# A change to a kernel

A Trainium2 kernel in raw Bass. Each change is traced through the code before it is run; then its result is given, and at the end why.

## The inputs

From the reference program:

~~~python
kernel_name = 'mk_gnn_preln_d2_gnn_r32_e39a25'
~~~

The reference program's inputs, by name, type and shape:

~~~text
x: float32 [3125, 128]
src: int32 [103125]
dst: int32 [103125]
edge_attr_64: float32 [103125, 64]
L0_gnn_W1: float32 [128, 256]
L0_gnn_a_src1: float32 [256]
L0_gnn_a_dst1: float32 [256]
L0_gnn_b1: float32 [256]
L0_gnn_W2: float32 [256, 128]
L0_gnn_a_src2: float32 [128]
L0_gnn_a_dst2: float32 [128]
L0_gnn_b2: float32 [128]
L1_gnn_W: float32 [128, 128]
L1_gnn_att_src: float32 [128]
L1_gnn_att_dst: float32 [128]
L1_gnn_bias: float32 [128]
L1_gnn_We: float32 [64, 128]
L1_gnn_be: float32 [128]
~~~

## The kernel

This version passes the check below. Parts that the changes do not touch are left out, as marked.

~~~python
from collections import namedtuple
from contextlib import ExitStack
import concourse.bass as bass
from concourse import mybir
def gat_stack_kernel(nc, x, edges, apart, W1, a_src1, a_dst1, b1, W2, a_src2, a_dst2, b2,
                     W3, a_src3, a_dst3, b3, out):
    fp32, bf16 = mybir.dt.float32, mybir.dt.bfloat16
    i32, u8, fp8 = mybir.dt.int32, mybir.dt.uint8, mybir.dt.float8e3
    ALU, ACT, AX = mybir.AluOpType, mybir.ActivationFunctionType, mybir.AxisListType
    MAX_OVER_PARTITIONS = bass.bass_isa.ReduceOp.max
    N, D = x.shape
    E = edges.shape[0]
    H1 = W1.shape[1]
    KH = H1 // 128
    P = 125
    T = N // P
    WQ = 5
    NW = N // WQ
    WC = T * WQ
    WG = NW // P
    TW = P // WQ
    SLOTS = 256
    REAL = SLOTS - WQ
    KC = SLOTS // 128
    LANES = KC
    EP = E // P
    SAMPLE = 33
    NS = EP // SAMPLE
    CAP, HALVED = 31, 0.5
    CT = 5
    NC = T // CT
    CD = CT * P
    CW = CD // WQ
    RING = 8
    LEAD = 5
    HW = D + 1
    AW = D + 2
    EX = EP + T
    U = 10
    EPS, SLOPE = 1e-5, 0.2
    SPAN_LIMIT = 100.0
    UNIT = SPAN_LIMIT / HALVED
    BIG = 1e30
    LARGEST = 3.4028234663852886e38
    MAGIC = 12582912.0
    assert T * P == N and NW * WQ == N and WG * P == NW and EP * P == E and NS * SAMPLE == EP
    assert EX % U == 0 and WC == P
    SPLIT = (0, 16, 32, 48, 64, 80, 96, 112, P)
    JT = len(SPLIT) - 1
    NT = NC * JT
    WMAX = 16
    COLS = 128
    OH = COLS * WMAX * KC
    SCRATCH = 13960
    x_v = x.rearrange("(t p) f -> p t f", p=P)
    out_v = out.rearrange("(t p) f -> p t f", p=P)
    rest_d = nc.dram_tensor("count_rest", (P, T, N), fp32).ap()
    g_d = nc.dram_tensor("g_lines", (3, T * P), fp32).ap()
    ext_d = nc.dram_tensor("ext_lines", (5, 2 * P), fp32).ap()
    ctx = ExitStack()
    with ctx:
        def sb(name, shape, dt=fp32):
            return ctx.enter_context(nc.sbuf_tensor(name, shape, dt))
        def sem(name):
            return ctx.enter_context(nc.semaphore(name))
        C = sb("C", [P, NW * WC], fp8)
# ... lines 67 to 153 left out
        NSL = WG * SLOTS
# ... lines 155 to 176 left out
        raw = scratch[0:P, raw_at:raw_at + CT * HW].rearrange("p (t f) -> p t f", f=HW)
        agg = scratch[0:P, at:at + CT * D].rearrange("p (t f) -> p t f", f=D)
        at += CT * D
        gn = scratch[0:P, at:at + CT * D].rearrange("p (t f) -> p t f", f=D)
        at += CT * D
        featT = scratch[0:D, at:at + CD]
        at += CD
        h1T = scratch[:, at:at + KH * CD].rearrange("p (k n) -> p k n", k=KH)
        at += KH * CD
        side = scratch[0:P, at:at + CD]
        side_c = scratch[0:P, at + CD:at + 2 * CD]
        at += 2 * CD
        assert at <= 2 * OH and raw_at + CT * HW <= SCRATCH and g_at + 1440 + U * 3 * P <= SCRATCH and 2 * OH + NSL <= SCRATCH
        ps = ctx.enter_context(nc.psum_tensor("ps", [128, 8 * 512], fp32))
        SMALL = 2944
        mu, e_same, m_top = (ps[0:P, SMALL + 8 * i:SMALL + 8 * i + CT] for i in range(3))
        zk = ps[0:P, SMALL + 24:SMALL + 24 + 3 * CT].rearrange("p (i t) -> p i t", i=3)
        def tiles(at, n=CT, width=P, rows=P):
            return ps[0:rows, at:at + 128 * n].rearrange("p (t c) -> p t c", c=128)[:, :, 0:width]
        def acc_at(t):
            return 512 * (t // 3) + HW * (t % 3)
        ROWU, TOP1, TOP0, WORK, NEW = 1024, 1664, 2304, 3072, 3072
        ROWV = TOP1
        def work_at(i):
            return WORK + 128 * i
        def new_at(t):
            return NEW + 512 * (t // 3) + AW * (t % 3)
        acc3 = [ps[0:P, 0:3 * HW].rearrange("p (t f) -> p t f", f=HW),
                ps[0:P, 512:512 + 2 * HW].rearrange("p (t f) -> p t f", f=HW)]
        new3 = [ps[0:P, NEW:NEW + 3 * AW].rearrange("p (t f) -> p t f", f=AW),
                ps[0:P, NEW + 512:NEW + 512 + 2 * AW].rearrange("p (t f) -> p t f", f=AW)]
        PREP, VEC, CNT, COV = 1024, 2048, 3584, 3648
        DIF, KEYS0, KEYS_AT = 2560, (0, 512), (0, KC * P)
        G0T, AB0 = (3584, 512), (3584 + 4 * P, 512 + 4 * P)
        HALF = [(0, 8, 1024), (8, WMAX, 2048)]
        LAST_AT = 3072
        IOTA = 3072
        iota_ps = ps[:, IOTA:IOTA + COLS * LANES // 2].bitcast(bf16).rearrange("p (c n) -> p c n", c=COLS)
        def place(t, j):
            return LAST_AT if j and t == NT - 1 else HALF[j][2]
        edges_in = sem("edges_in")
        x_in = sem("x_in")
        weights_in = sem("weights_in")
        consts = sem("consts")
        iota_ready = sem("iota_ready")
        iota_copied = sem("iota_copied")
        dve_consts = sem("dve_consts")
        before_ok = sem("before_ok")
        steps_ps = sem("steps_ps")
        steps_sb = sem("steps_sb")
        first_in = sem("first_in")
        before_sum = sem("before_sum")
        start_lin = sem("start_lin")
        starts_ok = sem("starts_ok")
        gather_in = sem("gather_in")
        keys_ok = sem("keys_ok")
        key_lin = sem("key_lin")
        clamp_ok = sem("clamp_ok")
        covered_ok = sem("covered_ok")
        late_ok = sem("late_ok")
        inside_ok = sem("inside_ok")
        covered_sum = sem("covered_sum")
        flag_ok = sem("flag_ok")
        held_ok = sem("held_ok")
        held_lin = sem("held_lin")
        general_ok = sem("general_ok")
        keys_T = sem("keys_T")
        keys_sb = sem("keys_sb")
        prep_T = sem("prep_T")
        prep_sb = sem("prep_sb")
        prep_v = sem("prep_v")
        prep_done = sem("prep_done")
        hots_ok = sem("hots_ok")
        half_ok = [sem("half0_ok"), sem("half1_ok")]
        half_out = [sem("half0_out"), sem("half1_out")]
        gen_lin = sem("gen_lin")
        gen_hots = sem("gen_hots")
        gen_mm = sem("gen_mm")
        gen_sum = sem("gen_sum")
        gen_kept = sem("gen_kept")
        gen_out = sem("gen_out")
        gen_over = sem("gen_over")
        gen_plane = sem("gen_plane")
        gen_stored = sem("gen_stored")
        counts_done = sem("counts_done")
        g0_ready = sem("g0_ready")
        g0_T = sem("g0_T")
        g0_sb = sem("g0_sb")
        ab0_ps = sem("ab0_ps")
        ab_ready = sem("ab_ready")
        h_ones = sem("h_ones")
        ext_lin = sem("ext_lin")
        ext_ready = sem("ext_ready")
        ext_out = sem("ext_out")
        ext_in = sem("ext_in")
        extg_ready = sem("extg_ready")
        scal_lin = sem("scal_lin")
        sig_ready = sem("sig_ready")
        unit_ready = sem("unit_ready")
        cut_ready = sem("cut_ready")
        back_low = sem("back_low")
        all_ready = sem("all_ready")
        within_lin = sem("within_lin")
        mode_ready = sem("mode_ready")
        b2_added = sem("b2_added")
        b3_added = sem("b3_added")
        exps_ready = sem("exps_ready")
        g_done = sem("g_done")
        rneg_ready = sem("rneg_ready")
        ga_loaded = sem("ga_loaded")
        lines_stored = sem("lines_stored")
        acc_half = sem("acc_half")
        raw_half = sem("raw_half")
        back_ready = sem("back_ready")
        kappa_ready = sem("kappa_ready")
        y_scaled = sem("y_scaled")
        prod_done = sem("prod_done")
        over_done = sem("over_done")
        rowmax_ok = sem("rowmax_ok")
        first_max = sem("first_max")
        pool_done = sem("pool_done")
        uv_ready = sem("uv_ready")
        e_ready = sem("e_ready")
        mx_done = sem("mx_done")
        p_ready = sem("p_ready")
        h_copied = sem("h_copied")
        back_lin = sem("back_lin")
        careful_g0 = sem("careful_g0")
        careful_b2 = sem("careful_b2")
        careful_lin = sem("careful_lin")
        careful_ext = sem("careful_ext")
        careful_extg = sem("careful_extg")
        careful_scal = sem("careful_scal")
        kappa_one = sem("kappa_one")
        arrived = sem("arrived")
        x_again = sem("x_again")
        y_ready = sem("y_ready")
        careful_y = sem("careful_y")
        out_done = sem("out_done")
        rest_in = sem("rest_in")
        rest_e = sem("rest_e")
        rest_mx = sem("rest_mx")
        rest_p = sem("rest_p")
        rest_pe = sem("rest_pe")
        Steps = namedtuple("Steps", "top_done top_T top_max m_lin rows_ready pe_done raw_ready raw_used z_lin rz_ready "
                                    "x_ready ln_lin ln_stats ln_pool ln_ready g_ready feat_T feat_sb h1_ps h1_half "
                                    "h1_rest h1_sb new_ps new_sb res_lin")
        F = Steps(*(sem(name) for name in Steps._fields))
        K = Steps(*(sem("careful_" + name) for name in Steps._fields))
        N_WEIGHTS, N_CONSTS, KEY_STEPS = 15, 8, 9
        LAYERS = 3
        Q = LAYERS * NC
        AHEAD = 5
        PASS_AHEAD = 6
        EARLY_TILES = 15
        LATE = 20
        FEATS = tuple((t, min(t + 4, T)) for t in range(0, T, 4))
        OWN = ((), (15, 18, 20, 22), (1, 4, 7, 10, 13, 15, 18, 20, 22), (1, 5, 9, 13, 16, 19, 22), (0, 2, 4, 7, 10, 12, 14, 16, 18, 20, 22))
        KEYS_TILE = 4
        FEAT_AT = tuple(KEYS_TILE + 2 + r for r in range(len(FEATS)))
        EXT_AT = FEAT_AT[-1] + 2
        OVER_AT = EXT_AT + 1
        EXPS_AT = OVER_AT + 1
        SECOND = 0
        EARLY_AT, EARLY_TO = EXPS_AT + 4, NT - 4
        EARLY = {t: [] for t in range(NT)}
        for n_ in range(T + SECOND):
            EARLY[EARLY_AT + n_ * (EARLY_TO - EARLY_AT) // (T + SECOND)].append((n_ // T, n_ % T))
        MOVE_AT = max(t for t in range(NT) if any(q == 0 for q, s in EARLY[t])) + 1
        def slot_left(p):
            last = T + p - RING - (1 if p < RING else 0)
            return 1 + max(t for t in EARLY if divmod(last, T) in EARLY[t])
        AHEAD_OF_LAYERS = {t: [p for p in range(SECOND, SECOND + PASS_AHEAD) if p not in OWN[1] and t == slot_left(p)]
                           for t in range(NT + 1)}
        B2_AT = (4, 8, 10, 14, 16)
        ODD = tuple(range(3, T, 2))
        MORE = (0, 6, 12, 18, 22)
        TURN_MORE = (20, 22)
        At = namedtuple("At", "tops chain kappa z stats pool pe act rest_pe rest_act")
        CAREFUL = (At(1, (3, 4, 5, 6), 6, (8, 9, 10), None, (14,), (12, 15, 21), (14, 17, 23), 18, 20),
                   At(1, (3, 4, 5, 6), 6, (8, 9, 10), (13, 14), (14, 19), (18, None, 21), (16, 20, 23), None, None),
                   At(1, (3, 4, 5, 6), 6, (8, 9, 10), None, (14, 17, 20), (None,) * 3, (None,) * 3, None, None))
        FIRST_LAYER = (None,
                       At(14, (15, 15, 16, 16), 16, (17, 17, 18), None, (23,), (21, 23, 27), (23, 25, 29), 25, 27),
                       At(10, (11, 11, 12, 12), 12, (13, 13, 14), None, (20,), (17, 20, 25), (19, 22, 27), 22, 24),
                       At(4, (5, 5, 6, 6), 6, (7, 7, 8), None, (16,), (13, 16, 22), (15, 18, 24), 19, 21))
        USUAL = (At(1, (3, 4, 5, 6), 6, (8, 9, 10), None, (14,), (12, 15, 21), (14, 17, 23), 18, 20),
                 At(1, (2, 2, 3, 3), 4, (4, 4, 4), (9, 9), (11, 15), (15, None, 17), (14, 16, 19), None, None),
                 At(1, (3, 4, 5, 6), 6, (8, 9, 10), None, (14, 17, 20), (None,) * 3, (None,) * 3, None, None))
        BEFORE_LAST = (At(1, (3, 4, 5, 6), 6, (8, 9, 10), None, (14,), (12, 14, 19), (13, 16, 21), 17, 18),
                       At(1, (2, 2, 3, 3), 4, (4, 4, 4), (9, 9), (11, 15), (15, None, 17), (14, 16, 19), None, None))
        TURN = (At(None, (1, 1, 2, 2), 3, (3, 3, 3), None, (11,), (7, 9, 13), (9, 12, 15), 11, 13),
                At(None, (1, 1, 2, 2), 3, (3, 3, 3), (8, 8), (11, 15), (13, None, 15), (13, 14, 16), None, None))
        EXPS = {(0, 0): 1, (1, 0): 2, (1, EARLY_TILES): 3, (1, LATE): 4, (2, 0): 5, (2, EARLY_TILES): 6, (2, LATE): 7}
        EXT_NO = (1, 2, 4)
        LINES = {(0, 0): 1, (1, 0): 2, (1, EARLY_TILES): 3, (2, 0): 4, (2, EARLY_TILES): 5}
        HALVES = ((0, 3), (3, CT))
        def turn(q):
            return q and q % NC == 0
        def spread_tops(q, k0, k1, s0, s1):
            return tuple((s0 + (k - k0) * (s1 - s0) // (k1 - k0), q, k) for k in range(k0, k1))
        AFTER = T
        FIRST_TOPS = (None,
                      spread_tops(0, AHEAD, T, 0, 13) + spread_tops(1, 0, 10, 14, 25) + spread_tops(1, 10, 14, AFTER, AFTER),
                      spread_tops(1, 14, T, 0, 10) + spread_tops(2, 0, 17, 10, 25) + spread_tops(2, 17, 21, AFTER, AFTER),
                      spread_tops(2, 21, T, 0, 4) + spread_tops(3, 0, T, 4, 24) + spread_tops(4, 0, AHEAD, AFTER, AFTER))
        def pool_tiles(q):
            if q < len(OWN):
                return tuple(s for s in range(T) if s not in OWN[q])
            if q < NC:
                return ODD
            if turn(q):
                return tuple(sorted(ODD + TURN_MORE))
            return tuple(sorted(ODD + MORE[(1 if q < 2 * NC else 0):]))
        POOL_OF = tuple(pool_tiles(q) for q in range(Q))
        FIRST_OWN = {q: {min(s for s in range(t, T) if s not in POOL_OF[q]): t for t in (0, EARLY_TILES, LATE)}
                     for q in range(NC, Q, NC)}
        def post_at(q):
            L = (q - 1) // NC
            if q < len(FIRST_LAYER):
                return FIRST_LAYER[q]
            return TURN[L] if turn(q) else BEFORE_LAST[L] if q % NC == NC - 1 and L < 2 else USUAL[L]
        def in_odd(k, q=None):
            if q in (1, 2):
                return k % 2 == 1 and not any(at_ == AFTER and (c, k) == (q, k_) for at_, c, k_ in FIRST_TOPS[q])
            return k >= AHEAD and k % 2 == 1
        LAST_ODD = max(k for k in range(T) if in_odd(k))
        def tops_before_rows(q):
            if q in (2, 3):
                c, k = min((c, k) for at_, c, k in FIRST_TOPS[q - 1] if at_ == AFTER)
                return c * (T + 1) + k
            return q * (T + 1) if q > 1 else 0
        def top_at(q, k):
            if turn(q) and k >= LATE:
                return (21, 21, 22, 22, 23)[k - LATE]
            return (k - AHEAD) * (T - 3) // (T - 1 - AHEAD)
        def join_at(q):
            return top_at(q, T - 1) if turn(q) else top_at(q, T - 1) + 1
        def rows_at(q):
            return 23 if turn(q) else 22
        def pool_no(q, s):
            return sum(len(POOL_OF[i]) for i in range(q)) + sum(1 for i in POOL_OF[q] if i < s)
        def by_pool(q, s):
            return q == 0 and not (s % 4 == 3 and s < 16) or q == 1 and s < SECOND
        def act_no(q, s):
            return sum(1 for i in range(q + 1) for k in POOL_OF[i] if (i, k) < (q, s) and not by_pool(i, k))
        def max_no(q, s):
            return pool_no(q, s) - act_no(q, s)
        def prod_no(q, s):
            return q * T + s - pool_no(q, s)
        def pass_at(q, s):
            if turn(q) and s >= LATE:
                return q * T + 20 + (s - LATE) // 2
            if q and turn(q - 1) and s < PASS_AHEAD:
                return q * T + max(s - PASS_AHEAD, LATE + 2 - T)
            return q * T + s - PASS_AHEAD
        def slot_free(n):
            s = n % T
            return n - RING if s < RING else n - (RING - 1) if s < T - 1 else n - (T - 1)
        block = ctx.enter_context(nc.Block())
        @block.sync
        def _(sp):
            sp.dma_start(sample_i[:, :], apart[0, :, :]).then_inc(edges_in, 16)
            sp.dma_start(w1[:, :], W1).then_inc(weights_in, 16)
            sp.dma_start(w2[:, :, 0:D], W2.rearrange("(k p) f -> p k f", p=128)).then_inc(weights_in, 16)
            sp.dma_start(w3[:, 0:D], W3).then_inc(weights_in, 16)
            for k in range(KH):
                sp.dma_start(b1c[:, k:k + 1], b1[128 * k:128 * (k + 1)].unsqueeze(1)).then_inc(weights_in, 16)
            for i, a in enumerate((a_src1, a_dst1)):
                for k in range(KH):
                    sp.dma_start(av1[:, k, i:i + 1], a[128 * k:128 * (k + 1)].unsqueeze(1)).then_inc(weights_in, 16)
            for v, pair in ((av2, (a_src2, a_dst2)), (av3, (a_src3, a_dst3))):
                for i, a in enumerate(pair):
                    sp.dma_start(v[:, i:i + 1], a.unsqueeze(1)).then_inc(weights_in, 16)
            sp.dma_start(b2r[:, :], b2.unsqueeze(0).broadcast_to([P, D])).then_inc(weights_in, 16)
            sp.dma_start(b3r[:, :], b3.unsqueeze(0).broadcast_to([P, D])).then_inc(weights_in, 16)
            sp.wait_ge(first_in, 16)
            sp.dma_start(xr[:, :, :], x_v).then_inc(x_in, 16)
            sp.wait_ge(gather_in, 16 * (WG - 1))
            sp.wait_ge(x_in, 16)
            sp.dma_start(edge_sb[:, :, :], edges.rearrange("(p k) c -> p k c", p=P)).then_inc(edges_in, 16)
            sp.wait_ge(edges_in, 32)
            def store(c):
                sp.wait_ge(y_ready, c + 1)
                sp.dma_start(out_v[:, c * CT:(c + 1) * CT, :], xr[:, c * CT:(c + 1) * CT, :]).then_inc(out_done, 16)
            def write_lines(L, t0, t1):
                sp.wait_ge(g_done, LINES[L, t0])
                sp.dma_start(g_d[L, t0 * P:t1 * P].rearrange("(t p) -> p t", p=P), g_row[L % 2][:, t0:t1],
                             allow_slow_non_contiguous=True).then_inc(lines_stored, 16)
            def ga_load(q):
                L, c = q // NC, q % NC
                sp.wait_ge(lines_stored, 16 * LINES[L, 0 if L == 0 or c < EARLY_TILES // CT else EARLY_TILES])
                if q > 1:
                    sp.wait_ge(over_done, act_no(q - 1, 0))
                    sp.wait_ge(first_max, max_no(q - 1, 0))
                if q:
                    sp.wait_ge(ga_loaded, 16 * q)
                sp.dma_start(ga[q % 2], g_d[L, c * CD:(c + 1) * CD].unsqueeze(0).broadcast_to([P, CD])
                             ).then_inc(ga_loaded, 16)
            def write_extremes(e):
                sp.wait_ge(ext_ready, e + 1)
                sp.dma_start(ext_d[e, :].rearrange("(p i) -> p i", i=2), ext[:, :]).then_inc(ext_out, 16)
            def spread_extremes(e):
                sp.wait_ge(ext_out, 16 * (e + 1))
                sp.dma_start(ext_rows, ext_d[e, :].unsqueeze(0).broadcast_to([P, 2 * P])).then_inc(ext_in, 16)
            def chunk(q):
                L, c = q // NC, q % NC
                for s in range(T):
                    if s == 0 and q and q < Q - 1 and c < NC - 1:
                        ga_load(q + 1)
                    if c == NC - 1 and L < LAYERS - 1:
                        if s == 1:
                            write_extremes(2 * L + 1)
                        if s == 3:
                            spread_extremes(2 * L + 1)
                        if s == 9:
                            write_lines(L + 1, 0, EARLY_TILES)
                        if s == 16:
                            ga_load(q + 1)
                    if turn(q):
                        if s == LATE:
                            write_extremes(2 * L)
# ... lines 499 to 570 left out
            def norm_scalars(S, var, mean, r, nb, half, n):
                g.tensor_scalar(r, var, EPS, None, ALU.add).then_inc(S.ln_pool, 1)
                pool.wait_ge(S.ln_pool, n + 1)
                g.tensor_tensor(r, r, half, ALU.pow).then_inc(S.ln_pool, 1)
                g.tensor_scalar(nb, mean, -1.0, None, ALU.mult).then_inc(S.ln_pool, 1)
                pool.wait_ge(S.ln_pool, n + 3)
                g.tensor_tensor(nb, nb, r, ALU.mult).then_inc(S.ln_ready, 1)
# ... lines 578 to 606 left out
            def normalise_first(r):
                t0, t1 = FEATS[r]
                h, by = hA[:, t0:t1, 0:D], [P, t1 - t0, D]
                g.tensor_tensor(h, xr[:, t0:t1, :], rstd[:, t0:t1].unsqueeze(2).broadcast_to(by), ALU.mult).then_inc(key_lin, 1)
                pool.wait_ge(key_lin, KEY_STEPS + 2 * r + 1)
                g.tensor_tensor(h, h, nbias[:, t0:t1].unsqueeze(2).broadcast_to(by), ALU.add).then_inc(key_lin, 1)
                pool.wait_ge(key_lin, KEY_STEPS + 2 * r + 2)
                g.tensor_scalar(h, h, LARGEST, 0.0, ALU.min, ALU.max).then_inc(g0_ready, 1)
# ... lines 615 to 635 left out
            def units(L, t0, t1):
                g.tensor_scalar(a_unit[L % 2][:, t0:t1], ab[L][:, t0:t1, 0], wide_ext[L % 2][:, 1:2], 1.0 / UNIT,
                                ALU.add, ALU.mult).then_inc(unit_ready, 1)
            def cuts(L, t0, t1):
                g.tensor_scalar(b_cut[L % 2][:, t0:t1], ab[L][:, t0:t1, 1], wide_ext[L % 2][:, 1:2], 1.0 - SLOPE,
                                ALU.min, ALU.mult).then_inc(cut_ready, 1)
# ... lines 642 to 652 left out
            def first_maximum(q, s):
                n = q * T + s
                if s == 0:
                    pool.wait_ge(ga_loaded, 16 * (q + 1))
                if n >= RING and n != T - 1:
                    pool.wait_ge(F.pe_done, slot_free(n))
                g.tensor_scalar(slot[s], ga[q], LARGEST, r_src[0][:, s:s + 1], ALU.min, ALU.max).then_inc(first_max, 1)
            def block_product(q, s):
                if by_pool(q, s):
                    first_maximum(q, s)
                    pool.wait_ge(first_max, max_no(q, s) + 1)
                else:
                    pool.wait_ge(rowmax_ok, act_no(q, s) + 1)
                g.tensor_tensor(slot[s], slot[s], C5[:, q % NC, s, :], ALU.mult).then_inc(pool_done, 1)
            def scaled(S, q):
                pool.wait_ge(S.rz_ready, q + 1)
                pool.wait_ge(S.feat_T, min(q, NC))
                g.tensor_tensor(agg, raw[:, :, 0:D], rz[:, :].unsqueeze(2).broadcast_to([P, CT, D]),
                                ALU.mult).then_inc(S.raw_used, 1)
# ... lines 672 to 704 left out
            def last_bias():
                xc = xr[:, (NC - 1) * CT:T, :]
                pool.wait_ge(F.g_ready, NC)
                g.tensor_tensor(xc, xc, b3r[:, :].unsqueeze(1).broadcast_to([P, CT, D]), ALU.add).then_inc(b3_added, 1)
# ... lines 709 to 711 left out
            def second_bias(t):
                g.tensor_tensor(xr[:, t, :], xr[:, t, :], b2r[:, :], ALU.add).then_inc(b2_added, 1)
# ... lines 714 to 771 left out
        def _(dve):
# ... lines 773 to 797 left out
            def node_statistics():
                dve.wait_ge(x_in, 16)
                for t in range(T):
                    last = v.bn_stats(bn6[:, t, :], xr[:, t, :])
                last.then_inc(F.ln_lin, 1)
                dve.wait_ge(F.ln_lin, 1)
                for t in range(T):
                    last = v.bn_aggr(mv[:, t, :], bn6[:, t, :])
                last.then_inc(F.ln_stats, 1)
# ... lines 807 to 823 left out
            def late_inside():
                ok, dl = k_ok[:, 1:WG, :], k_dl[:, 1:WG, :]
                dve.wait_ge(clamp_ok, 1)
                v.tensor_tensor(ok, ok, dl, ALU.is_equal).then_inc(inside_ok, 1)
                dve.wait_ge(inside_ok, 1)
                v.tensor_reduce(covered[:, 1:2], ok, AX.XY, ALU.add).then_inc(covered_ok, 1)
# ... lines 830 to 859 left out
            def extremes(L, t0, t1, most=None):
                a = ab[L][:, t0:t1, 0]
                v.tensor_scalar(a_neg[:, t0:t1], a, -1.0, None, ALU.mult).then_inc(ext_lin, 1)
                return v.tensor_reduce(ext[:, 0:1] if most is None else most, a, AX.X, ALU.max)
            def extremes_early(L):
                if L:
                    dve.wait_ge(F.new_sb, (L - 1) * NC + EARLY_TILES // CT)
                    dve.wait_ge(ext_out, 16 * (2 * L - 1))
                else:
                    dve.wait_ge(ab_ready, len(FEATS))
                t1 = EARLY_TILES if L else T
                extremes(L, 0, t1)
                dve.wait_ge(ext_lin, EXT_NO[L])
                v.tensor_reduce(ext[:, 1:2], a_neg[:, 0:t1], AX.X, ALU.max).then_inc(ext_ready, 1)
# ... lines 874 to 885 left out
            def over_nodes(e, into, done):
                dve.wait_ge(ext_in, 16 * (e + 1))
                v.tensor_reduce(into[:, :], ext_rows.rearrange("p (n i) -> p i n", i=2), AX.X, ALU.max).then_inc(done, 1)
# ... lines 889 to 925 left out
            def negative_r(L, t0, t1):
                dve.wait_ge(exps_ready, EXPS[L, t0])
                v.tensor_scalar(r_neg[L % 2][:, t0:t1], r_src[L % 2][:, t0:t1], -1.0, None, ALU.mult).then_inc(rneg_ready, 1)
            for t in range(KEYS_TILE + 1, NT - 1):
                one_hots(t)
                if t == EXT_AT:
                    extremes_early(0)
                if t == OVER_AT:
                    over_nodes(0, extg[0], extg_ready)
                    first_scalars()
            def top_step(S, unit, q, s):
# ... lines 937 to 942 left out
                if same:
                    dve.wait_ge(S.top_done, n + same[-1] + 1)
                elif q:
                    dve.wait_ge(S.top_done, n)
                if s == LAST_ODD and q:
                    dve.wait_ge(S.top_T, q)
                dest = top_a if s == LAST_ODD else top
                if same:
                    v.scalar_tensor_tensor(dest, counts, unit[:, s:s + 1], top, ALU.min, ALU.max).then_inc(S.top_done, 1)
                else:
                    v.tensor_scalar(dest, counts, unit[:, s:s + 1], None, ALU.min).then_inc(S.top_done, 1)
            def join_tops(S, q):
                dve.wait_ge(S.top_done, q * (T + 1) + T)
                v.tensor_tensor(top_a, top_a, ps[0:P, TOP0:TOP0 + CD], ALU.max).then_inc(S.top_done, 1)
            def maxima(S, q, part, scale, low):
                tc = slice(q % NC * CT, (q % NC + 1) * CT)
# ... lines 959 to 969 left out
            def back_factor(q):
                L, c = q // NC, q % NC
                dve.wait_ge(F.m_lin, 2 * q + 2)
                dve.wait_ge(kappa_ready, q)
                v.scalar_tensor_tensor(back[:, :], m_top[:, :], -1.0, back_of[L % 2][:, c * CT:(c + 1) * CT], ALU.mult,
                                       ALU.add).then_inc(back_ready, 1)
            def fast_maxima(q, part):
                L, c = q // NC, q % NC
                if part == 1:
                    dve.wait_ge(back_low, LINES[L, 0 if L == 0 or c < EARLY_TILES // CT else EARLY_TILES])
                if part < 3:
                    maxima(F, q, part, UNIT, b_low[L % 2])
                else:
                    back_factor(q)
# ... lines 984 to 1005 left out
            def statistics(S, q):
                c = q % NC
                dve.wait_ge(S.x_ready, c + 1)
                dve.wait_ge(S.ln_ready, c + 1)
                for t in range(CT):
                    last = v.bn_stats(bn6c[:, t, :], xr[:, c * CT + t, :])
                last.then_inc(S.ln_lin, 1)
            def aggregate(S, q):
                dve.wait_ge(S.ln_lin, q % NC + 2)
                for t in range(CT):
                    last = v.bn_aggr(mvc[:, t, :], bn6c[:, t, :])
                last.then_inc(S.ln_stats, 1)
# ... lines 1018 to 1027 left out
            def next_top(q, k):
                L = q // NC
                if turn(q) and k in (0, EARLY_TILES, LATE):
                    dve.wait_ge(unit_ready, 3 * L - 1 + (0, EARLY_TILES, LATE).index(k))
                top_step(F, a_unit[L % 2], q, k)
            def first_tops(q, s):
                for at_, c, k in FIRST_TOPS[q]:
                    if at_ == s:
                        next_top(c, k)
                        if k == T - 1:
                            join_tops(F, c)
# ... lines 1039 to 1127 left out
            def general_counts():
                dve.wait_ge(general_ok, 2)
                dve.wait_ge(edges_in, 32)
                with dve.If(dve.value_load(general[0:1, 0:1], min_val=0, max_val=1)):
                    n = [0]
                    def then(ins):
                        n[0] += 1
                        ins.then_inc(gen_lin, 1)
                        dve.wait_ge(gen_lin, n[0])
# ... lines 1137 to 1155 left out
                    HAND = EX // U
# ... lines 1157 to 1189 left out
            def rest_steps(q):
                with dve.If(dve.value_load(general[0:1, 0:1], min_val=0, max_val=1)):
                    with dve.Fori(0, T) as s:
                        dve.wait_ge(rest_e, q * T + s + 1)
                        v.tensor_tensor(side_c, slot[LEAD - 1], side_c, ALU.max).then_inc(rest_mx, 1)
                        dve.wait_ge(rest_mx, q * T + s + 1)
                        dve.wait_ge(rest_in, 16 * (q * T + s + 1))
                        v.scalar_tensor_tensor(slot[LEAD - 1], side_c, 2.0, rest_sb, ALU.min,
                                               ALU.mult).then_inc(rest_p, 1)
# ... lines 1199 to 1219 left out
            def careful_after(q, s):
                at_ = CAREFUL[q // NC]
                if s in at_.z:
                    sums_inverse(K, q, at_.z.index(s))
                if at_.stats and s == at_.stats[0]:
                    statistics(K, q)
                if at_.stats and s == at_.stats[1]:
                    aggregate(K, q)
# ... lines 1228 to 1274 left out
        def _(act):
# ... lines 1276 to 1280 left out
            def copy_keys(g):
                for i, (key, minus) in enumerate(((key_lo, 0.0), (key_col, -1.0))):
                    act.wait_ge(keys_T, 2 * g + (2 if g else i + 1))
                    at_, apart_ = (KEYS_AT[i], P) if g else (KEYS0[i], 128)
                    a_.activation(key[:, g, :, :].rearrange("p w k -> p k w"),
                                  ps[:, at_:at_ + KC * apart_].rearrange("p (k c) -> p k c", c=apart_)[:, :, 0:P],
                                  ACT.Copy, bias=minus).then_inc(keys_sb, 1)
# ... lines 1288 to 1297 left out
            def counts_out(t, i):
                c, first, n = t // JT, SPLIT[t % JT], SPLIT[t % JT + 1] - SPLIT[t % JT]
                w0, w1_ = HALF[i][0], min(HALF[i][1], n)
                act.wait_ge(half_ok[i], t + 1)
                rows = slice((first + w0) * WQ, (first + w1_) * WQ)
                a_.activation(C5[:, c, :, rows].rearrange("p t (w q) -> p t w q", q=WQ),
                              tiles(place(t, i), w1_ - w0).rearrange("p w (t q) -> p t w q", q=WQ),
                              ACT.Copy, scale=HALVED, saturate=False).then_inc(half_out[i], 1)
            def features_out(r):
                n = FEATS[r][1] - FEATS[r][0]
                act.wait_ge(g0_T, r + 1)
                if r:
                    act.wait_ge(ab0_ps, r)
                a_.activation(featT0[:, 0:n * P], ps[0:D, G0T[r % 2]:G0T[r % 2] + n * P], ACT.Copy).then_inc(g0_sb, 1)
            def attention_out(r):
                t0, t1 = FEATS[r]
                act.wait_ge(ab0_ps, r + 1)
                a_.activation(ab[0][:, t0:t1, :], ps[0:P, AB0[r % 2]:AB0[r % 2] + 2 * (t1 - t0)].rearrange("p (t i) -> p t i", i=2),
                              ACT.Copy).then_inc(ab_ready, 1)
            def exps_src(L, t0, t1):
                a = ab[L][:, t0:t1, 0]
                a_.activation(r_src[L % 2][:, t0:t1], a, ACT.Exp, bias=sigma[L % 2][:, :], scale=-(1.0 - SLOPE))
                a_.activation(e_src[L % 2][:, t0:t1], a, ACT.Exp, bias=tau[L % 2][:, :]).then_inc(exps_ready, 1)
            def exps_dst(L, t0, t1):
                act.wait_ge(cut_ready, LINES[L, t0])
                a_.activation(g_row[L % 2][:, t0:t1], b_cut[L % 2][:, t0:t1], ACT.Exp,
                              bias=sigma[L % 2][:, :]).then_inc(g_done, 1)
            def first_negative_r():
                act.wait_ge(exps_ready, 1)
                a_.activation(r_neg[0][:, :], r_src[0][:, :], ACT.Copy, scale=-1.0).then_inc(rneg_ready, 1)
            def copy_featT(S, q):
                act.wait_ge(S.feat_T, q + 1)
                a_.activation(featT.rearrange("p (t n) -> p t n", n=P), tiles(WORK, rows=D),
                              ACT.Copy).then_inc(S.feat_sb, 1)
            def hidden(S, c):
                act.wait_ge(S.h1_ps, c + 1)
                for k in range(KH):
                    a_.activation(h1T[:, k, 0:4 * P].rearrange("p (t n) -> p t n", n=P),
                                  tiles(work_at(4 * k), 4, rows=128), ACT.Relu, bias=b1c[:, k:k + 1]).then_inc(S.h1_half, 1)
            def hidden_rest(S, c):
                act.wait_ge(S.h1_rest, c + 1)
                for k in range(KH):
                    last = a_.activation(h1T[:, k, 4 * P:CT * P], ps[0:128, work_at(k):work_at(k) + P], ACT.Relu,
                                         bias=b1c[:, k:k + 1])
                last.then_inc(S.h1_sb, 1)
            def new_features(S, q):
                L, c = q // NC, q % NC
                act.wait_ge(S.new_ps, q + 1)
                for i, (t0, t1) in enumerate(((0, 3), (3, CT))):
                    tc = slice(c * CT + t0, c * CT + t1)
                    a_.activation(hA[:, tc, 0:D], new3[i][:, :, 0:D], ACT.Copy)
                    last = a_.activation(ab[L + 1][:, tc, :], new3[i][:, :, D:AW], ACT.Copy)
                last.then_inc(S.new_sb, 1)
            def normalise(S, c):
                act.wait_ge(S.ln_ready, c + 2)
                act.wait_ge(S.feat_T, NC + c)
                for t in range(CT):
                    last = a_.activation(gn[:, t, :], xr[:, c * CT + t, :], ACT.Relu, bias=nbias[:, t:t + 1],
                                         scale=rstd[:, t:t + 1])
                last.then_inc(S.g_ready, 1)
# ... lines 1358 to 1384 left out
            def factors(q):
                c = q % NC
                act.wait_ge(back_ready, q + 1)
                a_.activation(kappa[:, c * CT:(c + 1) * CT], back[:, :], ACT.Exp).then_inc(kappa_ready, 1)
# ... lines 1389 to 1406 left out
            def count_stage():
                ahead = [p for p in POOL_OF[0] if not by_pool(0, p)]
                for t in range(NT):
# ... lines 1410 to 1418 left out
                    counts_out(t, 0)
                    if t - 1 in FEAT_AT:
                        attention_out(FEAT_AT.index(t - 1))
                    if t in FEAT_AT:
                        features_out(FEAT_AT.index(t))
                    counts_out(t, 1)
                    while ahead and (0, ahead[0]) in EARLY.get(t + 2, ()):
# ... lines 1426 to 1455 left out
                    for i in (q, q + 1):
                        for p in POOL_OF[i] if i < Q else ():
                            if pass_at(i, p) == q * T + s:
                                row_maximum(i, p)
            count_stage()
            act.wait_ge(half_out[0], NT + 1)
            act.wait_ge(half_out[1], NT + 1)
            for q in range(1, Q):
                chunk(q)
            factors(Q - 1)
            move_sums(Q - 1, True)
            def exps(A, B, a, al, out_sem):
                a_.activation(A.rearrange("p (t n) -> p t n", n=P), tiles(ROWU), ACT.Exp, bias=a)
                a_.activation(B.rearrange("p (t n) -> p t n", n=P), tiles(ROWV), ACT.Exp,
                              bias=al).then_inc(out_sem, 1)
            def rest_steps(q):
                with act.If(act.value_load(general[0:1, 0:1], min_val=0, max_val=1)):
                    act.wait_ge(K.pe_done, q * T + LEAD)
                    with act.Fori(0, T) as s:
                        act.wait_ge(rest_pe, q * T + s + 1)
                        one = bass.ds(s, 1)
                        exps(slot[LEAD - 1], side_c, ab[q // NC][:, one, 0], a_leak[:, one], rest_e)
            def careful_sums(q):
                act.wait_ge(K.pe_done, (q + 1) * T)
                if q:
                    act.wait_ge(K.raw_used, q)
                a_.activation(raw[:, 0:3, :], acc3[0], ACT.Copy)
                a_.activation(raw[:, 3:CT, :], acc3[1], ACT.Copy).then_inc(K.raw_ready, 1)
            def careful_chunk(q):
                L, c = q // NC, q % NC
                act.wait_ge(K.rows_ready, q + 1)
                for s in range(T):
                    n = q * T + s
                    if n >= LEAD:
                        act.wait_ge(K.pe_done, n - (LEAD - 1))
                    if n:
                        act.wait_ge(p_ready, n)
                    exps(slot[s], side, ab[L][:, s, 0:1], a_leak[:, s:s + 1], e_ready)
                    if c:
                        if s == 3:
                            careful_sums(q - 1)
                        after_sums(K, q - 1, CAREFUL[L], s)
                    if s == LEAD - 1:
                        rest_steps(q)
            def careful():
                act.drain().then_inc(arrived, 1)
                act.wait_ge(arrived, 5)
                act.wait_ge(K.ln_ready, 1)
                for t in range(T):
                    last = a_.activation(hA[:, t, 0:D], xr[:, t, :], ACT.Relu, bias=nbias[:, t:t + 1],
                                         scale=rstd[:, t:t + 1])
                last.then_inc(careful_g0, 1)
                act.wait_ge(careful_g0, 1)
                act.wait_ge(h_ones, 1)
                for L in range(LAYERS):
                    if L:
                        act.wait_ge(K.new_sb, L * NC)
                        act.wait_ge(K.pe_done, L * NC * T)
                    a_.activation(hB3[:, :, :], hA[:, :, :], ACT.Copy).then_inc(h_copied, 1)
                    for c in range(NC):
                        careful_chunk(L * NC + c)
                    careful_sums(L * NC + NC - 1)
                    for s in range(T):
                        after_sums(K, L * NC + NC - 1, CAREFUL[L], s)
            act.wait_ge(mode_ready, 1)
            with act.If(act.value_load(slow[0:1, 0:1], min_val=0, max_val=1)):
                careful()
        @block.tensor
        def _(pe):
            mm, tr = nc.tensor.matmul, nc.tensor.transpose
            pe.wait_ge(start_lin, 1)
            pe.wait_ge(consts, N_CONSTS)
            mm(ps[0:P, DIF:DIF + NS], step_up, sampled[:, :], start=True, stop=True).then_inc(steps_ps, 1)
            pe.wait_ge(before_ok, 1)
            pe.wait_ge(steps_sb, 1)
            for g in range(WG):
                last = mm(ps[0:P, CNT + 32 * g:CNT + 32 * g + NS + 1], after_first[:, P * g:P * (g + 1)], steps,
                          start=True, stop=True)
            last.then_inc(before_sum, 1)
            for i, key in enumerate((k_lo, k_hi)):
                pe.wait_ge(keys_ok, i + 1)
                for k in range(KC):
                    n = KEYS0[i] + 128 * k
                    last = tr(ps[0:128, n:n + P], key[:, 0, 128 * k:128 * (k + 1)], ident[0:P, 0:P])
                last.then_inc(keys_T, 1)
            pe.wait_ge(weights_in, 16 * N_WEIGHTS)
            pe.wait_ge(consts, N_CONSTS)
            for k in range(KH):
                tr(ps[:, PREP + 128 * k:PREP + 128 * (k + 1)], w1[:, 128 * k:128 * (k + 1)], ident[:, :])
            for k in range(KH):
                tr(ps[:, PREP + 256 + 128 * k:PREP + 384 + 128 * k], w2[:, k, 0:D], ident[:, :])
            tr(ps[:, PREP + 512:PREP + 640], w3[:, 0:D], ident[:, :]).then_inc(prep_T, 1)
            pe.wait_ge(prep_sb, 1)
            for k in range(KH):
                mm(ps[:, VEC:VEC + 2], w1T[:, k, :], av1[:, k, :], start=(k == 0), stop=(k == KH - 1))
            for k in range(KH):
                mm(ps[:, VEC + 2 + 2 * k:VEC + 4 + 2 * k], w2T[:, k, :], av2[:, :], start=True, stop=True)
            mm(ps[:, VEC + 6:VEC + 8], w3T[:, :], av3[:, :], start=True, stop=True).then_inc(prep_v, 1)
            pe.wait_ge(prep_done, 1)
            def sum_covered():
                pe.wait_ge(covered_ok, 2)
                mm(ps[0:P, COV:COV + 1], ones_f[:, :], covered[:, 0:1], start=True, stop=False)
                mm(ps[0:P, COV:COV + 1], ones_f[:, :], covered[:, 1:2], start=False, stop=True).then_inc(covered_sum, 1)
            def transpose_keys(g):
                pe.wait_ge(flag_ok, 1)
                pe.wait_ge(late_ok, 2)
                if g > 1:
                    pe.wait_ge(keys_sb, 2 * g)
                for i, key in enumerate((k_lo, k_hi)):
                    for k in range(KC):
                        n = KEYS_AT[i] + P * k
                        last = tr(ps[0:128, n:n + P], key[:, g, 128 * k:128 * (k + 1)], ident[0:P, 0:P])
                    last.then_inc(keys_T, 1)
            def features(r):
                t0, t1 = FEATS[r]
                pe.wait_ge(g0_ready, r + 1)
                if r == 1:
                    pe.wait_ge(keys_sb, 2 * 2)
                if r > 1:
                    pe.wait_ge(ab_ready, r - 1)
                for t in range(t0, t1):
                    n = G0T[r % 2] + P * (t - t0)
                    last = tr(ps[0:D, n:n + P], hA[:, t, 0:D], ident[0:P, 0:P])
                last.then_inc(g0_T, 1)
            def attention_terms(r):
                t0, t1 = FEATS[r]
                pe.wait_ge(g0_sb, r + 1)
                for t in range(t1 - t0):
                    last = mm(ps[0:P, AB0[r % 2] + 2 * t:AB0[r % 2] + 2 * t + 2], featT0[:, P * t:P * (t + 1)], w1v[:, :],
                              start=True, stop=True)
                last.then_inc(ab0_ps, 1)
            def count(t, by_halves=False):
                i, n = t % 2, SPLIT[t % JT + 1] - SPLIT[t % JT]
                for j, (w0, w1_, _) in enumerate(HALF):
                    at_ = place(t, j)
                    if j == 0 or by_halves:
                        pe.wait_ge(hots_ok, t + 1 + j)
                    pe.wait_ge(half_out[j], t + 1)
                    for w in range(w0, min(w1_, n)):
                        o = at_ + 128 * (w - w0)
                        for k in range(KC):
                            last = mm(ps[0:128, o:o + WC], hot_lo[i][:, w, :, k], hot_col[i][:, w, :, k],
                                      start=(k == 0), stop=(k == KC - 1))
                    last.then_inc(half_ok[j], 1)
            def top_transpose(S, q):
                pe.wait_ge(S.top_done, (q + 1) * (T + 1))
                if q:
                    pe.wait_ge(S.top_max, q)
                for t in range(CT):
                    last = tr(ps[0:P, work_at(t):work_at(t) + P], top_a[:, P * t:P * (t + 1)], ident[0:P, 0:P])
                last.then_inc(S.top_T, 1)
            def fast_rows(q):
                L, c = q // NC, q % NC
                if c == 0:
                    pe.wait_ge(g_done, LINES[L, 0])
                elif L and c == EARLY_TILES // CT:
                    pe.wait_ge(g_done, LINES[L, EARLY_TILES])
                if q > 1:
                    pe.wait_ge(prod_done, prod_no(q, 0))
                for t in range(CT):
                    if t == CT - 1 and q > 1:
                        pe.wait_ge(F.top_done, tops_before_rows(q))
                    last = tr(ps[0:P, ROWU + 128 * t:ROWU + 128 * t + P],
                              g_row[L % 2][:, c * CT + t:c * CT + t + 1].broadcast_to([P, P]), ident[0:P, 0:P])
                last.then_inc(F.rows_ready, 1)
            def products(A, feat, out_sem, opens, closes, drained=0):
                for t in range(CT):
                    if drained and t == 0:
                        pe.wait_ge(raw_half, drained)
                    if drained and t == 3:
                        pe.wait_ge(F.raw_ready, drained)
                    last = mm(ps[0:P, acc_at(t):acc_at(t) + HW], A[:, P * t:P * (t + 1)], feat,
                              start=opens and t in (0, 3), stop=closes, skip_group_check=True)
                last.then_inc(out_sem, 1)
            def last_products(q):
                for t0, t1 in ((0, 3), (3, CT)):
                    for s in (T - 2, T - 1):
                        for t in range(t0, t1):
                            last = mm(ps[0:P, acc_at(t):acc_at(t) + HW], slot[s][:, P * t:P * (t + 1)],
                                      hB3[:, s, :], start=False, stop=s == T - 1, skip_group_check=True)
                        if t1 == CT:
                            last.then_inc(F.pe_done, 1)
                    if t1 < CT:
                        last.then_inc(acc_half, 1)
            def feat_transposes(S, q):
                if q // NC == 0:
                    pe.wait_ge(S.raw_used, q + 1)
                else:
                    pe.wait_ge(S.g_ready, q % NC + 1)
                pe.wait_ge(S.top_max, q + 1)
                source = (agg, gn)[q // NC]
                for t in range(CT):
                    last = tr(ps[0:D, work_at(t):work_at(t) + P], source[:, t, :], ident[0:P, 0:P])
                last.then_inc(S.feat_T, 1)
            def hidden(S, c):
                pe.wait_ge(S.feat_sb, c + 1)
                for k in range(KH):
                    for t in range(4):
                        o = work_at(4 * k + t)
                        last = mm(ps[:, o:o + P], w1[:, 128 * k:128 * (k + 1)], featT[:, P * t:P * (t + 1)],
                                  start=True, stop=True, skip_group_check=True)
                last.then_inc(S.h1_ps, 1)
            def hidden_rest(S, c):
                pe.wait_ge(S.h1_half, KH * c + 1)
                for k in range(KH):
                    o = work_at(k)
                    last = mm(ps[:, o:o + P], w1[:, 128 * k:128 * (k + 1)], featT[:, P * 4:P * CT],
                              start=True, stop=True, skip_group_check=True)
                last.then_inc(S.h1_rest, 1)
            def new_features(S, q):
                L, c = q // NC, q % NC
                if L == 0:
                    pe.wait_ge(S.h1_sb, c + 1)
                else:
                    pe.wait_ge(S.feat_sb, q + 1)
                for t in range(CT):
                    o = ps[0:P, new_at(t):new_at(t) + AW]
                    if L == 0:
                        for k in range(KH):
                            last = mm(o, h1T[:, k, P * t:P * (t + 1)], w2[:, k, :], start=(k == 0),
                                      stop=(k == KH - 1))
                    else:
                        last = mm(o, featT[:, P * t:P * (t + 1)], w3[:, :], start=True, stop=True)
                last.then_inc(S.new_ps, 1)
            def after_sums(S, q, at_, s):
                L = q // NC
                if s == at_.pe[0]:
                    feat_transposes(S, q)
                if L == 0 and s == at_.pe[1]:
                    hidden(S, q)
                if L == 0 and s == at_.rest_pe:
                    hidden_rest(S, q)
                if s == at_.pe[2]:
                    new_features(S, q)
            def first_block(q, s):
                pe.wait_ge(pool_done, pool_no(q, s) + 1)
                if q == 0 and s % CT == 0:
                    pe.wait_ge(y_scaled, s // CT + 1)
                if s < T - 2:
                    products(slot[s], hB3[:, s, :], F.pe_done, s == 0, False, q if s == 0 else 0)
                elif s == T - 1:
                    last_products(0)
            def count_stage():
                pe.wait_ge(keys_sb, 2)
                for t in range(NT):
                    if t == KEYS_TILE:
                        sum_covered()
                    if 0 < t - KEYS_TILE < WG:
                        transpose_keys(t - KEYS_TILE)
                    if t - 1 in FEAT_AT:
                        attention_terms(FEAT_AT.index(t - 1))
                    if t in FEAT_AT:
                        features(FEAT_AT.index(t))
                    count(t, t == NT - 1)
                    for q, s in EARLY.get(t, ()):
                        first_block(q, s)
            def chunk(q):
                L, c = q // NC, q % NC
                for s in range(SECOND if q == 1 else 0, T):
                    if s in POOL_OF[q]:
                        pe.wait_ge(pool_done, pool_no(q, s) + 1)
                    else:
                        pe.wait_ge(prod_done, prod_no(q, s) + 1)
                    if c == 0 and s % CT == 0:
                        pe.wait_ge(y_scaled, L * NC + s // CT + 1)
                    if s < T - 2:
                        products(slot[s], hB3[:, s, :], F.pe_done, s == 0, False, q if s == 0 else 0)
                    elif s == T - 1:
                        if q == Q - 1:
                            top_transpose(F, q)
                        last_products(q)
                    if q:
                        if s == post_at(q).tops:
                            if 1 < q <= 2 * NC:
                                pe.wait_ge(F.new_sb, q - 1)
                            top_transpose(F, q - 1)
                        after_sums(F, q - 1, post_at(q), s)
                    if 1 < q <= len(FIRST_LAYER):
                        after_sums(F, q - 2, post_at(q - 1), s + T)
                    if s == rows_at(q) and q < Q - 1:
                        fast_rows(q + 1)
                    if s == T - 1 and c == NC - 1 and L < LAYERS - 1:
                        pe.wait_ge(F.new_sb, q)
                        top_transpose(F, q)
            count_stage()
            pe.wait_ge(half_out[0], NT + 1)
            fast_rows(1)
            pe.wait_ge(half_out[1], NT + 1)
            for q in range(1, Q):
                chunk(q)
            def general_counts():
                pe.wait_ge(general_ok, 2)
                with pe.If(pe.value_load(general[0:1, 0:1], min_val=0, max_val=1)):
                    HAND = EX // U
                    pe.wait_ge(half_out[0], NT + 1)
                    pe.wait_ge(half_out[1], NT + 1)
                    with pe.Fori(0, P) as b:
                        pe.wait_ge(gen_out, b + 1)
                        mm(ps[0:P, 0:512], zeros[:, 0:P], zeros[:, 0:512], start=True, stop=False)
                        mm(ps[0:P, 512:512 + P], zeros[:, 0:P], zeros[:, 0:P], start=True, stop=False)
                        with pe.Fori(0, HAND) as i:
                            pe.wait_ge(gen_hots, b * HAND + i + 1)
                            for u in range(U):
                                for w in range(WQ):
                                    last = mm(ps[0:P, 128 * w:128 * w + WC], g_hot[:, u, 0, :], g_hot[:, u, 1 + w, :],
                                              start=False, stop=False, skip_group_check=True)
                            last.then_inc(gen_mm, 1)
                        mm(ps[0:P, 0:512], zeros[:, 0:P], zeros[:, 0:512], start=False, stop=True)
                        mm(ps[0:P, 512:512 + P], zeros[:, 0:P], zeros[:, 0:P], start=False,
                           stop=True).then_inc(gen_sum, 1)
            def careful_rows(q):
                pe.wait_ge(uv_ready, q + 1)
                if q:
                    pe.wait_ge(e_ready, q * T)
                for i, at_ in enumerate((ROWU, ROWV)):
                    for t in range(CT):
                        last = tr(ps[0:P, at_ + 128 * t:at_ + 128 * t + P],
                                  uv[:, i, t:t + 1].broadcast_to([P, P]), ident[0:P, 0:P])
                last.then_inc(K.rows_ready, 1)
            def rest_steps(q):
                with pe.If(pe.value_load(general[0:1, 0:1], min_val=0, max_val=1)):
                    with pe.Fori(0, T) as s:
                        pe.wait_ge(rest_p, q * T + s + 1)
                        products(slot[LEAD - 1], hB3[:, bass.ds(s, 1), :].rearrange("p o f -> p (o f)"),
                                 rest_pe, False, False)
# ... lines 1781 to 1814 left out
def kernel(**inputs):
# ... lines 1816 to 1832 left out
    aps = {n: nc.dram_tensor("in_" + n, a.shape, mb.dt.from_np(a.dtype), kind="ExternalInput").ap()
           for n, a in arrays.items()}
    out = nc.dram_tensor("out", inputs["x"].shape, mb.dt.float32, kind="ExternalOutput").ap()
# ... lines 1836 to 1839 left out
~~~

## The check

Each version is built for the chip and then run in the instruction-level simulator with its race detector on. The run must end, and the outputs must be finite and agree with the reference within bounds. A version can fail by a data race, a semaphore race, a deadlock, NaN or inf, wrong values, a read of memory that it has not written, or a refusal by the build. The simulator fills memory that was never written with NaN and refuses most reads of bytes that still belong to an earlier tile.

## Change 1, to the kernel above

~~~diff
--- before.py
+++ after.py
@@ -1613,8 +1613,6 @@
                 if q > 1:
                     pe.wait_ge(prod_done, prod_no(q, 0))
                 for t in range(CT):
-                    if t == CT - 1 and q > 1:
-                        pe.wait_ge(F.top_done, tops_before_rows(q))
                     last = tr(ps[0:P, ROWU + 128 * t:ROWU + 128 * t + P],
                               g_row[L % 2][:, c * CT + t:c * CT + t + 1].broadcast_to([P, P]), ident[0:P, 0:P])
                 last.then_inc(F.rows_ready, 1)
~~~

### Trace

1. The only hunk is in `fast_rows(q)` on TensorE. It deletes `pe.wait_ge(F.top_done, tops_before_rows(q))`, which ran before the last transpose (t == CT - 1) for q > 1. It touches the PSUM columns from ROWU and the semaphore F.top_done. No increment, shape or operand changes.

2. Addresses. `WC == P` with P = 125 and WQ = 5 gives T = 25. CT = 5 gives NC = 5 and CD = 625. A bank is 512 fp32. ROWU = 1024, and transpose t writes 1024 + 128*t for 125 columns. For t = 0..3 this is 1024..1532, all in bank 2. For t = 4 it is 1536..1660, in bank 3 (1536..2047). TOP1 = 1664 with 625 columns spans 1664..2288, banks 3 and 4. TOP0 = 2304 spans banks 4 and 5. The bytes of row tile 4 and TOP1 are disjoint, but they share bank 3 on the same partitions 0..124.

3. Who uses TOP1? `join_tops` reads `ps[0:P, TOP0:TOP0 + CD]`, and `in_odd` selects a second running maximum. The lines of top_step that bind `top` are left out (937 to 942). The printed `LAST_ODD` step writes top_a, and TOP1 is the only other region named for tops, so odd steps running in TOP1 is the printed reading. The removed wait, guarding exactly the one transpose that falls into bank 3, fits it. VectorE then reads and writes bank 3 during odd tops. The Trainium skill's PSUM page says two engines on one bank and quadrant at once is a collision, even at disjoint columns.

4. Which waits remain in `fast_rows`? `g_done`, and `pe.wait_ge(prod_done, prod_no(q, 0))`. Could the latter cover the tops, since products and tops both run on VectorE? For a usual chunk, take q = 10 called from chunk 9: POOL_OF[9] is ODD plus (6, 12, 18, 22), so VectorE makes product 24. The top for k = 23 has top_at = 18*22//19 = 20, k = 24 has 22, and the join has 23. The join waits for top_done to cover all T tops. If product 24 follows the join in its slot order, prod_done does imply the odd tops ended. So a usual chunk may well remain ordered without the removed line.

5. The early chunks differ. `chunk(1)` calls `fast_rows(2)` at s = 22. OWN[1] = (15, 18, 20, 22), so the last VectorE product of chunk 1 is s = 22. prod_no(2, 0) is met by that product; products 23 and 24 belong to Pool. FIRST_TOPS[1] has spread_tops(1, 0, 10, 14, 25), at slots 14 + k*11//10: k = 0 at 14, k = 5 at 19, k = 7 at 21, k = 8 at 22, k = 9 at 23. Then k = 10..13 are AFTER. The removed target was tops_before_rows(2) = 1*26 + 10 = 36, exactly tops through (1, 9).

6. Is (1, 9) odd? in_odd(9, 1) asks k odd and not AFTER: true. So the top (1, 9) accesses bank 3 at slot 23, one slot after product 22. Product 22 cannot signal its end. The AFTER steps 10..13 are excluded from in_odd, so they stay out of TOP1 while rows are present.

7. Does another wait on TensorE before `fast_rows(2)` order it? `top_transpose(F, 0)` at s = 14 waits top_done for 26, which covers chunk 0's tops only. `feat_transposes` at s = 21 waits raw_used and top_max for chunk 0. The s = 22 step waits prod_done for product 22. Pool and ACT waits for chunk 1 concern products and row maxima. None printed reaches top_done 36. The VectorE chunk loop is left out, but `first_tops(q, s)` issues entries by `at_ == s`, so (1, 9) belongs to slot 23.

8. Does VectorE hold (1, 9) until the rows are written? Its printed waits are `S.top_done` of the same parity and, at certain k, top_T or unit_ready. None names F.rows_ready. Nothing orders the two in the other direction either.

9. Chunk 2 repeats this: OWN[2] ends at 22, and (2, 15) sits at 10 + 15*15//17 = 23, odd and not AFTER, with `fast_rows(3)` at s = 22. In chunk 3, (3, 23) sits at 4 + 23*20//25 = 22; its place beside product 22 is not printed.

10. Could it be a hang or wrong values instead? Removing a wait adds no blocking. Row columns and TOP1 columns do not overlap, and no matmul accumulates there, so the values are sound unless the collision itself damages them. The fault met first should be the unordered access of TensorE and VectorE to PSUM bank 3 at `fast_rows(2)`. The forecast is a data race reported as a bank conflict.

Verdict before the run: it fails with a data race (chance of passing: 8 in 100).

### Result

The version failed with a data race.

~~~text
PsumBankConflict: PSUM bank conflict (core 0): PE WRITE(ps) and the earlier DVE WRITE(ps) both use PSUM bank 3, partitions 0-31, and nothing orders them: the earlier instruction is DVE instruction #217 and engine PE is only synchronized with DVE instructions through #215.
Prior Instruction I-1722 : DVE TensorScalarPtr wait:S[top_done]>=34 out=[dt.float32@ps_set+1664:[[4096, 125], [1, 625]]] in=[dt.float8e3@C_set+21250:[[78125, 125], [1, 625]], dt.float32@a_unit0_set+9:[[25, 125], [1, 1]], dt.float32@ps_set+1664:[[4096, 125], [1, 625]]] op0=AluOpType.min reverse0=False op1=AluOpType.max reverse1=False apply_transpose=False is_tensor_scalar_addr=False is_scalar_tensor_tensor=True is_tensor_tensor_scan=False negate_second_output=False  update:S[top_done]++1
Current Instruction I-13084 :  PE Matmult out=[dt.float32@ps_set+1536:[[4096, 125], [1, 125]]] in=[dt.float32@ident_set:[[128, 125], [1, 125]], dt.float32@g_row0_set+14:[[25, 125], [0, 125]]] start_tensor_calc=True stop_tensor_calc=True is_transpose=True tile_size=(128, 128) tile_position=(0, 0)  update:S[rows_ready]++1
~~~

## Trying a fix

Steps 5 to 7 found it: the DVE write at 1664 with `a_unit0_set+9` is top (1, 9), unordered before the PE write at 1536, both in bank 3. Chunks using `OWN` lack DVE product 24, so `fast_rows` through `len(OWN)` needs `top_done`; later chunks keep the wait removed.

~~~diff
--- before.py
+++ after.py
@@ -1614,4 +1614,6 @@
                     pe.wait_ge(prod_done, prod_no(q, 0))
                 for t in range(CT):
+                    if t == CT - 1 and 1 < q <= len(OWN):
+                        pe.wait_ge(F.top_done, tops_before_rows(q))
                     last = tr(ps[0:P, ROWU + 128 * t:ROWU + 128 * t + P],
                               g_row[L % 2][:, c * CT + t:c * CT + t + 1].broadcast_to([P, P]), ident[0:P, 0:P])
~~~

For q = 2 to 5 the last transpose again waits for the tops, with targets that the passing kernel already met, so no deadlock is added. From q = 6 on, DVE product 24 is waited for, and the last access to TOP1 belongs to slot 22 or earlier. The risk is the left-out DVE loop: if it issues product 24 before that access, the same bank conflict shows at a later chunk. That order is unlikely. Chance of passing: 86 in 100.

The patched version passed the check.

The run confirms that the wait kept for q = 2 to 5 closes the fault and that q = 6 to 14 pass without it; nothing was run on a chip. That product 24 follows the last TOP1 access there rests on the left-out VectorE loop, as the forecast said. The patch gives up four of the thirteen removals. For q = 5 it is likely more order than needed: top (4, 23) has slot 20, product 22 slot 22.

## Why change 1 failed

Between two engines, order is owed per PSUM bank and 32-partition quadrant, not per byte. The check's message demands it, and the Trainium skill's PSUM page says that a TensorE write overlapping a VectorE access in one bank and quadrant raises PSUM_COLLISION, even at disjoint columns, and can lose or corrupt data. Before the change, the `F.top_done` wait with target 36 protected the last transpose of `fast_rows(2)`. A chip would be harmed whenever the two accesses overlap in time (not run).

The trace in hindsight. The forecast of change 1 was right, and steps 5 and 6 decided it. Recounted, 14 + 99//10 = 23 and 26 + 10 = 36 hold, as do the bank sums of step 2. Step 3 rested on left-out lines of `top_step` for TOP1 as the odd region; the message settles it. Its `top_done` wait of 34 (26 + 7 + 1) also confirms the same-parity wait of step 8. Step 4 was conditional on unseen VectorE order in later chunks; the patched version, which has no such wait from q = 6 on, bears it out in the check. Step 9's repeat for (2, 15), slot 10 + 225//17 = 23, is sound arithmetic but was not shown alone, since the patched version keeps the wait there.

To carry over. When a wait before a PSUM access is removed, compute which bank and quadrants that access shares with another engine's buffer, then check whether the remaining waits cover an instruction of that engine at or after its last access there, especially in early chunks with their own schedule.
